# A change to a kernel

A Trainium2 kernel in raw Bass. Each change is traced through the code before it is run; then its result is given, and at the end why.

## The inputs

The reference program's inputs, by name, type and shape:

~~~text
x: float32 [16, 64, 256]
ctx_1024: float32 [16, 1601, 256]
L0_xattn_Wq: float32 [256, 256]
L0_xattn_bq: float32 [256]
L0_xattn_Wkv: float32 [256, 512]
L0_xattn_bkv: float32 [512]
L0_xattn_Wout: float32 [256, 256]
L0_xattn_bout: float32 [256]
L0_attn_w_qkv: float32 [256, 768]
L0_attn_w_out: float32 [256, 256]
L0_attn_b_out: float32 [256]
L0_ffn_gate_w: float32 [8, 256]
L0_ffn_w_gate: float32 [8, 256, 352]
L0_ffn_w_up: float32 [8, 256, 352]
L0_ffn_w_down: float32 [8, 352, 256]
L0_ffn_sw_gate: float32 [256, 704]
L0_ffn_sw_up: float32 [256, 704]
L0_ffn_sw_down: float32 [704, 256]
L1_xattn_W: float32 [256, 512]
L1_xattn_b: float32 [256]
L1_attn_mask: bool [4, 512]
L1_attn_W_qk: float32 [256, 1024]
L1_attn_W_v: float32 [256, 256]
L1_attn_W_out: float32 [256, 256]
L1_attn_b_out: float32 [256]
L1_attn_conv: float32 [8, 21]
L1_ffn_W1: float32 [8, 1024, 256]
L1_ffn_b1: float32 [8, 1024]
L1_ffn_W2: float32 [8, 256, 1024]
L1_ffn_b2: float32 [8, 256]
~~~

## The kernel

This version passes the check below. Parts that the changes do not touch are left out, as marked.

~~~python
import concourse.bass as bass
from concourse import mybir
from contextlib import ExitStack
f32 = mybir.dt.float32
f32r = mybir.dt.float32r
ALU = mybir.AluOpType
ACT = mybir.ActivationFunctionType
AX = mybir.AxisListType
P = 128
D = 256
CH = D // P
B, S = 16, 64
T = B * S // P
NK = 1601
NKP = NK + 1
# ... lines 16 to 20 left out
def ge(eng, sem, value):
    if isinstance(value, int) and value <= 0:
        return
    eng.wait_ge(sem, value)
RING = ("K", "V", "Q", "E", "W")
SCORES = ("mx", "st")
def xattn_phase(b, h, fill, chain, late):
    out, fill, late = [], list(fill), dict(late)
    for u in range(8):
        out.append(("mx", b, h, u))
        if fill and (u in (1, 3, 4, 6) or u >= 1 and len(fill) > 4):
            out.append(fill.pop(0))
    out += fill + chain[:2] + [("mt", b, h, 0)] + chain[2:3]
    for g in range(7):
        out.append(("st", b, h, g))
        if g == 0:
            out += chain[3:]
        if g >= 1:
            out.append(("pv", b, h, g - 1))
        out += late.get(g, [])
    return out + [("pv", b, h, 6)]
def xattn_order():
# ... lines 43 to 54 stand in the diff
CVCOLS = [(0, 800), (800, NKP)]
MXCOLS, MXN = [0, 400, 800, NK - 402], 402
DMAS_K, DMAS_Q = 12, 6
KROWS = 96 + 2 * 4
PIECE = NKP // 9
INIT_RAW, INIT_VALUES, INIT_ROWS, INIT_QUERIES, INIT_KEY_WEIGHTS = 1, 5, 7, 9, 10
TERMS = (0, 1, 0), (0, 0, 1)
def xattn_buffers(nc, ctx):
    sb = lambda n, s, d=f32: ctx.enter_context(nc.sbuf_tensor("xa_" + n, s, d))
    E = {
        "raw": sb("raw", [P, CH, NKP]),
        "KS": sb("keys", [KROWS, 8, NKP], f32r),
        "V": [sb(f"values{j}", [P, KT, VROW]) for j in range(2)],
        "wv": sb("wv", [P, CH, D]), "wk": sb("wk", [P, CH, D]),
# ... lines 69 to 75 stand in the diff
    sp.dma_start(X[:], w["x"].rearrange("(t p) n -> p t n", p=P)).then_inc(E["x_in"], 16)
    sp.dma_start(E["wk"][:], w["wk"]).then_inc(E["wk_in"], 16)
    for (lo, hi), landed in zip(CVCOLS, (E["raw_half"], E["raw_in"])):
        sp.dma_start(E["raw"][:, :, lo:min(hi, NK)], ctxT[0][:, :, lo:min(hi, NK)]).then_inc(landed, 16)
    sp.dma_start(consts[:], w["consts"]).then_inc(E["consts_in"], 16)
    sp.dma_start(E["wv"][:], w["wv"]).then_inc(E["wv_in"], 16)
    for n in ("wq", "bq", "bk", "bv", "wo"):
        sp.dma_start(E[n][:], w[n]).then_inc(E["w_in"], 16)
    sp.dma_start(E["bo"][:], w["bo"].rearrange("(a n) -> a n", a=1).to_broadcast([P, D])).then_inc(E["w_in"], 16)
def xattn_fill(nc, E):
    nc.gpsimd.memset(E["raw"][:, :, NK:NKP], 0.0).then_inc(E["init"], 1)
    for j in range(2):
        heads = E["V"][j][:, :, 0:H0 * VW].rearrange("p k (h s) -> p k h s", s=VW)
        nc.gpsimd.memset(heads[:, :, :, D0], 1.0).then_inc(E["init"], 1)
        nc.gpsimd.memset(E["V"][j][:, :, H0 * VW:VROW], 1.0).then_inc(E["init"], 1)
def xattn(nc, X, stats, lnT, consts, c, E, ln, w, csum):
    ctx = ExitStack()
    with ctx:
        sb = lambda n, s, d=f32: ctx.enter_context(nc.sbuf_tensor(n, s, d))
        sem = lambda n: ctx.enter_context(nc.semaphore(n))
        raw, KS, V, wo, bo = E["raw"], E["KS"], E["V"], E["wo"], E["bo"]
        wq, bq, bk, bvq = E["wq"], E["bq"], E["bk"], E["bv"]
        x_in, wk_in, wv_in, w_in, raw_in, init, rows_in = [E[n] for n in ("x_in", "wk_in", "wv_in", "w_in", "raw_in", "init", "rows_in")]
# ... lines 99 to 105 stand in the diff
        qtmp, qstage = sb("xa_qtmp", [P, 2, P]), sb("xa_qst", [P, 2, 2, P], f32r)
        PTN = 3
        PT = [sb(f"xa_pt{j}", [P, 2, 512]) for j in range(PTN)]
        o_sb = sb("xa_o", [P, 4, S])
        rec = sb("xa_rec", [P, 4, S])
        oN = sb("xa_on", [P, 4, P])
        mx = sb("xa_mx", [P, 4, 4])
# ... lines 113 to 116 left out
        wv = [sb(f"xa_wv{j}", [P, CH, D], f32r) for j in range(2)]
        SC = [ctx.enter_context(nc.psum_tensor(f"xa_sc{j}", [P, 2, 512], f32)) for j in range(2)]
        OP = [ctx.enter_context(nc.psum_tensor(f"xa_op{j}", [P, 512], f32)) for j in range(2)]
# ... lines 120 to 126 stand in the diff
        khi, klo = sem("xa_khi"), sem("xa_klo")
        kst_in = [sem(f"xa_kst_in{h}") for h in range(2)]
        q_in = [sem(f"xa_q_in{j}") for j in range(2)]
        sc_full = {k: sem(f"xa_{k}_full") for k in SCORES}
        mx_done, nm_done, mt_full, mrow = sem("xa_mx_done"), sem("xa_nm_done"), sem("xa_mt_full"), sem("xa_mrow")
        ex_done, pv_done, o_ev = sem("xa_ex_done"), sem("xa_pv_done"), sem("xa_o_ev")
        rec_done, on_done = sem("xa_rec_done"), sem("xa_on_done")
        stats_done = sem("xa_stats")
        qch = sem("xa_qch")
        order = xattn_order()
        ordinal, users = {}, {}
        for step in order:
# ... lines 139 to 147 left out
        def bank_before(step):
            users_ = users[RING if step[0] in RING else SCORES]
            n = users_.index(step)
# ... lines 151 to 156 stand in the diff
            def queries(t, j):
                for r in range(3):
                    for e in range(2):
                        sp.dma_start(QS[j][32 * r + 16 * e:32 * r + 16 * e + 16, :, e * S:(e + 1) * S].bitcast(f32),
# ... lines 161 to 170 stand in the diff
                        src.unsqueeze(1).to_broadcast([rows.stop - rows.start, 9 * (hi - lo), PIECE]))
# ... lines 172 to 187 stand in the diff
                    sp.wait_ge(sc_full["st"], nth(*step))
                    keys(b + 1, h)
                if k == "Q":
                    sp.wait_ge(init, INIT_QUERIES)
                    sp.wait_ge(free["Q"], nth(*step))
                    if b:
                        sp.wait_ge(sc_full["st"], nth("st", 2 * b - 2, 1, 6))
                    queries(b, 0)
                if (k, h, u) == ("mx", 0, 7) and b % 2 == 0:
                    if b:
                        sp.wait_ge(sc_full["st"], nth("st", b - 1, 1, 6))
                    queries(b // 2, 1)
        @block.gpsimd
        def _(pool):
            xattn_fill(nc, E)
            nc.gpsimd.memset(rec[0:8], 0.0).then_inc(init, 1)
            nc.gpsimd.memset(o_sb[0:8], 1.0).then_inc(init, 1)
            for j in range(2):
                nc.gpsimd.memset(QS[j][0:96].bitcast(f32), 0.0).then_inc(init, 1)
            pool.wait_ge(w_hi, 1)
            nc.gpsimd.tensor_tensor(wk[1][:], E["wk"][:], wk[0][:].bitcast(f32), ALU.subtract).then_inc(init, 1)
            for step in order:
# ... lines 210 to 216 stand in the diff
                    pool.wait_ge(hi_done, nth(*step) * 2)
                    lo, hi = CVCOLS[u]
                    nc.gpsimd.tensor_tensor(ctx_lo[:, :, lo:hi], raw[:, :, lo:hi],
                                            ctx_hi[:, :, lo:hi].bitcast(f32), ALU.subtract).then_inc(lo_done, 1)
                if k == "K":
                    lo, hi = KCOLS[u]
                    pool.wait_ge(khi, nth(*step))
                    nc.gpsimd.tensor_tensor(kstage[h][1][:, lo:hi], kraw[u % 2][:, 0:hi - lo],
                                            kstage[h][0][:, lo:hi].bitcast(f32), ALU.subtract).then_inc(klo, 1)
                if k == "E":
# ... lines 227 to 229 left out
                    nc.gpsimd.tensor_tensor(o_sb[:], o_sb[:], rec[:], ALU.mult).then_inc(on_done, 1)
                    pool.wait_ge(on_done, 2 * nth(*step) - 1)
                    nc.gpsimd.tensor_tensor(oN[:, :, (b % 2) * S:(b % 2 + 1) * S], o_sb[:],
                                            bvq[:].unsqueeze(2).to_broadcast([P, 4, S]), ALU.add).then_inc(on_done, 1)
        @block.scalar
        def _(act):
            act.wait_ge(wk_in, 16)
            nc.scalar.activation(wk[0][:], E["wk"][:], ACT.Copy).then_inc(w_hi, 1)
            act.wait_ge(var_done, 1)
            nc.scalar.activation(std[:], var[:], ACT.Sqrt).then_inc(std_done, 1)
            act.wait_ge(init, INIT_RAW)
            for (lo, hi), landed in zip(CVCOLS, (E["raw_half"], raw_in)):
                act.wait_ge(landed, 16)
                for ch in range(CH):
# ... lines 244 to 261 stand in the diff
                                         ACT.Identity, bias=bk[:, h:h + 1]).then_inc(free["K"], 1)
                    act.wait_ge(free["K"], nth(*step))
                    nc.scalar.activation(kstage[h][0][:, lo:hi], kr[:, 0:hi - lo], ACT.Copy).then_inc(khi, 1)
                elif k == "V":
# ... lines 266 to 270 left out
                    if u == 0 and b == 0:
                        act.wait_ge(init, INIT_VALUES)
                    vdst = V[b % 2][0:rows, 2 * u:2 * u + nt, 0:H0 * VW].rearrange("p k (h s) -> p k h s", s=VW)[:, :, :, 0:D0]
                    vsrc = PJ[bank(step)][0:rows, 0:nt * D].rearrange("p (k h s) -> p k h s", k=nt, s=D0)
                    for kk in range(nt):
                        ins = nc.scalar.activation(vdst[:, kk], vsrc[:, kk], ACT.Copy)
                    ins.then_inc(free["V"], 1)
                elif k == "st":
# ... lines 279 to 282 left out
                    nc.scalar.activation(PT[ptslot(step)][0:rows, 0:nt], SC[bank(step)][0:rows, 0:nt],
                                         ACT.Exp, scale=float(D0) ** -0.5).then_inc(ex_done, 1)
        @block.vector
        def _(dve):
            dve.wait_ge(x_in, 16)
            for t in range(T):
                nc.vector.bn_stats(stats[:, t], X[:, t]).then_inc(stat, 1)
            for t in range(T):
                dve.wait_ge(stat, t + 1)
                nc.vector.bn_aggr(mv[:, t], stats[:, t]).then_inc(stat, 1)
            dve.wait_ge(stat, 2 * T)
            nc.vector.tensor_scalar(var[:], mv[:, :, 1], 1e-5, None, ALU.add).then_inc(var_done, 1)
# ... lines 295 to 310 stand in the diff
                    if b == 0:
                        dve.wait_ge(init, INIT_RAW)
                    else:
                        dve.wait_ge(full["K"], nth("K", b - 1, 1, 2 * u + 1))
                        if u == 1:
# ... lines 316 to 321 stand in the diff
                    dve.wait_ge(sc_full["mx"], nth(*step))
                    if u == 0:
                        ge(dve, nm_done, nth("mt", b, h, 0) * 3 - 3)
                    nc.vector.tensor_reduce(mx[:, u // 2, 2 * (u % 2):2 * (u % 2) + 2],
                                            SC[bank(step)][:, :, 0:MXN], AX.X, ALU.max).then_inc(mx_done, 1)
                    if u == 7:
                        n0 = nth("mt", b, h, 0)
                        dve.wait_ge(mx_done, nth(*step))
                        nc.vector.tensor_reduce(nmx[:], mx[:], AX.X, ALU.max, negate=True).then_inc(nm_done, 1)
                        ge(dve, mt_full, n0 - 1)
                        dve.wait_ge(nm_done, n0 * 3 - 2)
                        nc.vector.tensor_copy(nm[:, :, 0], nmx[:]).then_inc(nm_done, 1)
                        dve.wait_ge(nm_done, n0 * 3 - 1)
                        nc.vector.tensor_tensor(nm[:, :, 1], nmx[:], nm[:, :, 0].bitcast(f32), ALU.subtract).then_inc(nm_done, 1)
                elif k == "mt":
                    dve.wait_ge(mt_full, nth(*step))
                    nc.vector.tensor_copy(QS[b % 2][96:KROWS, h::2, :],
# ... lines 339 to 344 stand in the diff
                    dve.wait_ge(qch, q0 * 2 - 1)
                    for j in range(2):
                        ge(dve, q_in[j], 16 * DMAS_Q * (q0 - 1))
                    nc.vector.tensor_copy(qstage[:, 0], qtmp[:]).then_inc(qch, 1)
                    dve.wait_ge(qch, q0 * 2)
                    nc.vector.tensor_tensor(qstage[:, 1], qtmp[:], qstage[:, 0].bitcast(f32), ALU.subtract).then_inc(free["Q"], 1)
                elif k == "E":
# ... lines 352 to 354 left out
                elif k == "W":
                    dve.wait_ge(full["W"], nth(*step))
                    dve.wait_ge(bo_added, T)
# ... lines 358 to 362 left out
                elif k == "pv" and u == 6:
                    dve.wait_ge(pv_done, nth(*step))
                    ge(dve, on_done, 2 * b)
                    nc.vector.tensor_copy(o_sb[:, 2 * h:2 * h + 2], OP[h][:, 0:2 * S].rearrange("p (a n) -> p a n", a=2)).then_inc(o_ev, 1)
        @block.tensor
# ... lines 368 to 380 stand in the diff
                    todo += [(l[0], r[0]), (l[0], r[1]), (l[1], r[0])]
                for n_, (l, r) in enumerate(todo):
                    last = mm(out, l, r, start=n_ == 0, stop=n_ == len(todo) - 1)
                return last
            def wait_bank(step):
# ... lines 386 to 389 left out
                pe.wait_ge({"mx": mx_done, "st": ex_done, "E": rec_done}.get(kind) or free[kind], nth(*before))
            for step in order:
                k, b, h, u = step
                if k in RING or k in SCORES:
# ... lines 394 to 401 stand in the diff
                    hs = slice(h * P, (h + 1) * P)
                    split_product(dst[:, 0:hi - lo], [(wk[0][:, ch, hs], wk[1][:, ch, hs]) for ch in range(CH)],
                                  [(ctx_hi[:, ch, lo:hi], ctx_lo[:, ch, lo:hi]) for ch in range(CH)]).then_inc(full["K"], 1)
                elif k == "V":
                    if (b, u) == (0, 0):
                        pe.wait_ge(wv_lo, 1)
                    for kk in range(2 if u < 6 else 1):
                        kt = 2 * u + kk
                        rows = P if kt < KT - 1 else KLAST
                        cs = slice(kt * P, kt * P + rows)
                        last = split_product(dst[0:rows, kk * D:(kk + 1) * D], [(ctx_hi[:, ch, cs], ctx_lo[:, ch, cs]) for ch in range(CH)],
                                             [(wv[0][:, ch, :], wv[1][:, ch, :]) for ch in range(CH)])
                    last.then_inc(full["V"], 1)
# ... lines 415 to 422 stand in the diff
                                      start=ch == 0, stop=ch == CH - 1)
                    last.then_inc(full["Q"], 1)
                elif k == "E":
                    pe.wait_ge(o_ev, nth(*step) * 2)
                    mm(dst[:, 0:4 * S], c["spread"][:], o_sb[:].rearrange("p a n -> p (a n)"), start=True, stop=True).then_inc(full["E"], 1)
                elif k == "W":
                    if u == 0:
                        pe.wait_ge(on_done, 2 * nth("E", 2 * b + 1, 0, 0))
                    for q in range(4):
# ... lines 432 to 439 stand in the diff
                    for kk in range(2):
                        lo = MXCOLS[2 * (u % 2) + kk]
                        last = mm(SC[bank(step)][:, kk, 0:MXN], QS[b % 2][0:96, pr, :], KS[0:96, pr, lo:lo + MXN], start=True, stop=True)
                    last.then_inc(sc_full["mx"], 1)
                elif k == "mt":
                    pe.wait_ge(nm_done, nth(*step) * 3)
                    ge(pe, o_ev, nth(*step) - 2)
                    mm(OP[h][96:KROWS, 0:P], nm[:].rearrange("p a r -> p (a r)").bitcast(f32), c["ident"][:],
                       start=True, stop=True, tile_position=(0, 96)).then_inc(mt_full, 1)
                elif k == "st":
                    if u == 0:
                        pe.wait_ge(rows_in, 16 * 5)
# ... lines 452 to 459 left out
                elif k == "pv":
# ... lines 461 to 472 left out
def stage_weights(nc, ctx, tag, sources, **shapes):
    W = {n: ctx.enter_context(nc.sbuf_tensor(f"{tag}_w_{n}", s, f32)) for n, s in shapes.items()}
    w_in = ctx.enter_context(nc.semaphore(f"{tag}_w_in"))
    return W, w_in, [(W[n][:], sources[n], w_in) for n in shapes]
LN_SEMS = ("stat", "var", "std", "norm", "tr", "ev_dve", "ev_act")
def layer_norm(nc, k, sems, X, stats, lnT, c, loads=(), also={}, y=None):
    ctx = ExitStack()
    with ctx:
        sb = lambda n, s, d=f32: ctx.enter_context(nc.sbuf_tensor(f"ln{k}_{n}", s, d))
        stat, var_done, std_done, norm, tr, ev_dve, ev_act = [sems[n] for n in LN_SEMS]
        s0, n0, t0 = k * (T + 1) + (T if k else 0), k * T, 4 * k
        a0 = s0 + (0 if k else T)
        mv = sb("mv", [P, T, 2])
        var, std, rstd = sb("var", [P, T]), sb("std", [P, T]), sb("rstd", [P, T])
        y = sb("y", [P, T, D]) if y is None else y
        PS = [ctx.enter_context(nc.psum_tensor(f"ln{k}_ps{j}", [P, 512], f32)) for j in range(4)]
        block = ctx.enter_context(nc.Block())
        @block.sync
        def _(sp):
# ... lines 492 to 494 left out
        def _(dve):
            if k == 0:
                for t in range(T):
                    nc.vector.bn_stats(stats[:, t], X[:, t]).then_inc(stat, 1)
            for t in range(T):
                if k == 0:
                    dve.wait_ge(stat, s0 + t + 1)
                nc.vector.bn_aggr(mv[:, t], stats[:, t]).then_inc(stat, 1)
            dve.wait_ge(stat, a0 + T)
            nc.vector.tensor_scalar(var[:], mv[:, :, 1], 1e-5, None, ALU.add).then_inc(var_done, 1)
            dve.wait_ge(std_done, k + 1)
            nc.vector.reciprocal(rstd[:], std[:]).then_inc(stat, 1)
            dve.wait_ge(stat, a0 + T + 1)
            for t in range(T):
                nc.vector.tensor_scalar(y[:, t], X[:, t], mv[:, t, 0:1], rstd[:, t:t + 1], ALU.subtract, ALU.mult).then_inc(norm, 1)
            for g in (1, 3):
                dve.wait_ge(tr, t0 + g + 1)
                nc.vector.tensor_copy(lnT[:, g % 2, (g // 2) * 512:(g // 2) * 512 + 512], PS[g][:]).then_inc(ev_dve, 1)
        @block.scalar
        def _(act):
            act.wait_ge(var_done, k + 1)
            nc.scalar.activation(std[:], var[:], ACT.Sqrt).then_inc(std_done, 1)
            if "act" in also:
                also["act"](act)
            for g in (0, 2):
                act.wait_ge(tr, t0 + g + 1)
                nc.scalar.activation(lnT[:, g % 2, (g // 2) * 512:(g // 2) * 512 + 512], PS[g][:], ACT.Copy).then_inc(ev_act, 1)
        @block.tensor
        def _(pe):
            for g in range(4):
                for a in range(4):
                    t = 4 * (g // 2) + a
                    pe.wait_ge(norm, n0 + t + 1)
                    last = nc.tensor.transpose(PS[g][:, a * P:(a + 1) * P], y[:, t, (g % 2) * P:(g % 2 + 1) * P], c["ident"])
                last.then_inc(tr, 1)
        @block.gpsimd
        def _(pool):
            if "pool" in also:
                also["pool"](pool)
def bias_row(nc, ctx, tag, source, w_in):
    row = ctx.enter_context(nc.sbuf_tensor(f"{tag}_brow", [P, D], f32))
    return row, [(row[:], source.rearrange("(a n) -> a n", a=1).to_broadcast([P, D]), w_in)]
def add_bias(nc, pool, X, row, w_in, loaded, added):
    pool.wait_ge(w_in, loaded)
    for t in range(T):
        nc.gpsimd.tensor_tensor(X[:, t], X[:, t], row[:], ALU.add).then_inc(added, 1)
ATTENTION_SEMS = ("ln_hi", "ln_lo", "w_hi", "w_lo", "pj", "pj_free", "v_free", "rot", "ones0", "ones1", "bias_added", "km_pool", "km_act", "v_in",
                  "s_full", "t_full", "o_full", "ot_full", "y_full", "mx", "sub", "exp", "t_ev", "rcp", "norm", "ot_ev", "y_ev", "stats")
def self_attention(nc, tag, sems, X, stats, lnT, c, W, w_in, bias, heads, dk, dv, mask, rope=False, conv_bias=None, loads=()):
# ... lines 544 to 548 left out
    with ctx:
        sb = lambda n, s, d=f32: ctx.enter_context(nc.sbuf_tensor(f"{tag}_{n}", s, d))
        sem = lambda n: ctx.enter_context(nc.semaphore(f"{tag}_{n}"))
# ... lines 552 to 554 left out
        WH, WL = [{n: sb(f"{x}_{n}", [P, CH, heads * dk], f32r) for n in names} for x in ("wh", "wl")]
# ... lines 556 to 562 left out
        mxt, rs = sb("mx", [P, heads]), sb("rs", [P, heads])
        oN, oT = sb("oN", [P, heads, dv]), sb("oT", [P, 2, P])
        bank = lambda n, k=1: ctx.enter_context(nc.psum_tensor(f"{tag}_{n}", [P, k, 512], f32))
# ... lines 566 to 570 left out
        ln_hi, ln_lo, w_hi, w_lo = [sems[n] for n in ("ln_hi", "ln_lo", "w_hi", "w_lo")]
# ... lines 572 to 575 left out
        mx_done, sub_done, exp_done = [sems[n] for n in ("mx", "sub", "exp")]
        t_ev, rcp_done, norm_done, ot_ev, y_ev = [sems[n] for n in ("t_ev", "rcp", "norm", "ot_ev", "y_ev")]
        if conv_bias is not None:
# ... lines 579 to 581 left out
            ext_done, ext_out, cb_in, bias_done = [sem(n) for n in ("ext_done", "ext_out", "cb_in", "bias")]
# ... lines 583 to 596 left out
        def projected(eng, half):
            eng.wait_ge(pj_free, T // 2 + half * (nproj // 2))
            if rope:
                eng.wait_ge(rot_done, half * (nproj // 4))
# ... lines 601 to 603 left out
        def zeros_and_ones(eng, e):
            rows_ = slice(e * S, (e + 1) * S)
            eng.memset(Vd[rows_, :, :, 1 - e, :], 0.0).then_inc(ones[e], 1)
            eng.memset(Vd[rows_, :, :, e, dv], 1.0).then_inc(ones[e], 1)
        @block.sync
        def _(sp):
            if conv_bias is not None:
                sp.dma_start(ext[:, E0:E0 + NPOS], conv).then_inc(cb_in, 16)
                sp.wait_ge(ext_done, 2)
                L = 2 * S - 1
                sp.dma_start(scratch.rearrange("h (r l) -> h r l", l=L), ext[:].unsqueeze(1).to_broadcast([heads, S, L])).then_inc(ext_out, 16)
# ... lines 615 to 621 left out
        def _(pe):
            mm = nc.tensor.matmul
            pe.wait_ge(w_in, loaded)
# ... lines 625 to 634 left out
            for m, (name, ch, g) in enumerate(order):
# ... lines 636 to 638 left out
                cs, ts = slice(ch * P, (ch + 1) * P), slice(g * 512, (g + 1) * 512)
# ... lines 640 to 663 left out
                    last = nc.tensor.transpose(TP[:, pr, :], Pr[:, 2 * pr:2 * pr + 2].rearrange("p e s -> p (e s)"), c["ident"])
# ... lines 665 to 679 left out
                    last = nc.tensor.transpose(OV[:, 1, k * P:(k + 1) * P], oN[:].rearrange("p h d -> p (h d)")[:, k * P:(k + 1) * P], c["ident"])
# ... lines 681 to 704 left out
        def _(pool):
            zeros_and_ones(nc.gpsimd, 0)
            pool.wait_ge(ones[0], 2)
            for m, name in enumerate(split_order):
                pool.wait_ge(w_hi, m + 1)
                nc.gpsimd.tensor_tensor(WL[name][:], W[name][:], WH[name][:].bitcast(f32), ALU.subtract).then_inc(w_lo, 1)
            add_bias(nc, pool, X, bias, w_in, loaded, bias_added)
            def place(t, j):
                tok = slice(t * P, (t + 1) * P)
                ge(pool, s_full, t - 1)
                for r in range(EA, RH):
                    for ch in range(NCH):
                        nc.gpsimd.tensor_tensor(Km[j][:, ch, :, r, :], KTt[:, ch, tok].rearrange("p (b s) -> p b s", b=2),
                                                mask[:, r:r + 1].unsqueeze(1).to_broadcast([P, 2, S]),
                                                ALU.mult).then_inc(km_pool, 1)
# ... lines 720 to 727 left out
        def _(dve):
# ... lines 729 to 744 left out
            turns = 0
# ... lines 746 to 799 left out
        def _(act):
# ... lines 801 to 858 left out
def expert_buffers(nc, ctx, w):
    sb = lambda n, s: ctx.enter_context(nc.sbuf_tensor(f"moe_{n}", s, f32))
# ... lines 861 to 864 left out
    w_in = ctx.enter_context(nc.semaphore("moe_w_in"))
    XG, YG = [nc.dram_tensor(f"moe_{n}", (NT * P, D), f32, kind="Internal").ap() for n in ("slots_in", "slots_out")]
# ... lines 867 to 872 left out
def shared_splits(nc, ctx, buffers, rows_done):
    _, _, _, gu_raw, dn_raw, w_in, loaded, _, _, _ = buffers
    gu = [[ctx.enter_context(nc.sbuf_tensor(f"moe_gu{j}{k}", [P, CH, 2, FE], f32r)) for k in range(2)] for j in range(2)]
    dn = [[ctx.enter_context(nc.sbuf_tensor(f"moe_dn{j}{k}", [P, 3, D], f32r)) for k in range(2)] for j in range(2)]
    hi, lo = [ctx.enter_context(nc.semaphore(f"moe_w_{n}")) for n in ("hi", "lo")]
    parts = ((gu[0], gu_raw[0]), (dn[0], dn_raw[0]), (gu[1], gu_raw[1]), (dn[1], dn_raw[1]))
    def high(act):
        act.wait_ge(w_in, loaded)
        for part, raw in parts:
            nc.scalar.activation(part[0][:], raw, ACT.Copy).then_inc(hi, 1)
    def low(pool, n):
        part, raw = parts[n]
        pool.wait_ge(hi, n + 1)
        nc.gpsimd.tensor_tensor(part[1][:], raw, part[0][:].bitcast(f32), ALU.subtract).then_inc(lo, 1)
    def first(pool):
        pool.wait_ge(*rows_done)
        low(pool, 0)
    return gu, dn, lo, low, {"act": high, "pool": first}
# ... lines 891 to 901 left out
def experts(nc, tag, X, y, stats, lnT, c, buffers, splits):
    ctx = ExitStack()
    with ctx:
        sb = lambda n, s, d=f32: ctx.enter_context(nc.sbuf_tensor(f"{tag}_{n}", s, d))
        sem = lambda n: ctx.enter_context(nc.semaphore(f"{tag}_{n}"))
        ex, gate, mc, _, _, w_in, loaded, XG, YG, last_experts = buffers
        gu, dn, w_lo, low_part, _ = splits
# ... lines 909 to 959 left out
        def _(sp):
# ... lines 961 to 974 left out
        def _(pe):
# ... lines 976 to 1032 left out
                        last = nc.tensor.transpose(XP[:, q, :], XS[i % NXS][:, q * P:(q + 1) * P], c["ident"])
# ... lines 1034 to 1050 left out
                        last = nc.tensor.transpose(HP[:, f, :], h32[i % 2][:, f * P:(f + 1) * P], c["ident"])
# ... lines 1052 to 1060 left out
        def _(act):
# ... lines 1062 to 1097 left out
        def _(pool):
# ... lines 1099 to 1119 left out
        def _(dve):
# ... lines 1121 to 1185 left out
            def multiplied(step):
# ... lines 1187 to 1199 left out
                V.tensor_tensor(h32[(j - 1) % 2][rows, cols], sg[(j - 1) % 2][rows, cols], GU[(j - 1) % 2][rows, 1, cols], ALU.mult).then_inc(mul_done, 1)
            def lower_part(n):
# ... lines 1202 to 1205 left out
                V.tensor_tensor(h[1][0:hi - lo, f, s_], h32[(nth("su", 1, n) - 1) % 2][0:hi - lo], h[0][0:hi - lo, f, s_].bitcast(f32),
                                ALU.subtract).then_inc(hlo_done[1], 1)
            for k in range(CH):
                dve.wait_ge(ln_hi, k + 1)
                V.tensor_tensor(lnL[:, k], lnT[:, k], lnH[:, k].bitcast(f32), ALU.subtract).then_inc(ln_lo, 1)
# ... lines 1211 to 1254 left out
def context_means(nc, csum, mean, wide, mean_done, wide_done):
    def add_parts(pool):
        nc.gpsimd.tensor_tensor(mean[:], csum[:, :, 0], csum[:, :, 1], ALU.add).then_inc(mean_done, 1)
    def widen(act):
        act.wait_ge(mean_done, 1)
        for k in range(CH):
            nc.scalar.activation(wide[:, k], mean[:, k].unsqueeze(2).to_broadcast([P, B, S]), ACT.Copy, scale=1.0 / NK).then_inc(wide_done, 1)
    return {"pool": add_parts, "act": widen}
def mean_context(nc, tag, X, stats, lnT, W, w_in, bias, wide, wide_done):
    ctx = ExitStack()
    with ctx:
        sem = lambda n: ctx.enter_context(nc.semaphore(f"{tag}_{n}"))
        PS = [ctx.enter_context(nc.psum_tensor(f"{tag}_ps{j}", [P, 512], f32)) for j in range(2)]
        full, read, bias_added, stats_done = [sem(n) for n in ("full", "read", "bias_added", "stats")]
        block = ctx.enter_context(nc.Block())
        @block.gpsimd
        def _(pool):
            add_bias(nc, pool, X, bias, w_in, 16 * 3, bias_added)
        @block.tensor
        def _(pe):
            pe.wait_ge(w_in, 16 * 3)
# ... lines 1276 to 1285 left out
        def _(dve):
# ... lines 1287 to 1297 left out
def grouped_ffn(nc, tag, X, lnT, c, w, W, w_in, out):
    ctx = ExitStack()
    with ctx:
        sb = lambda n, s, d=f32: ctx.enter_context(nc.sbuf_tensor(f"{tag}_{n}", s, d))
        sem = lambda n: ctx.enter_context(nc.semaphore(f"{tag}_{n}"))
# ... lines 1303 to 1308 left out
        b_in = sem("b_in")
        h_full, h_ev, y_full, y_ev = sem("h_full"), sem("h_ev"), sem("y_full"), sem("y_ev")
        r_done, out_done = sem("r_done"), [sem(f"out_done{j}") for j in range(2)]
        block = ctx.enter_context(nc.Block())
        @block.sync
        def _(sp):
            sp.dma_start(b1[:], w["b1"]).then_inc(b_in, 16)
            for t in range(NG, T):
                sp.wait_ge(y_full, t - NG + 1)
                sp.wait_ge(r_done, t - NG + 1)
                for dst, src in group_loads(w, W[t % NG], t):
                    sp.dma_start(dst, src).then_inc(w_in[t % NG], 16)
        @block.tensor
        def _(pe):
            mm = nc.tensor.matmul
            for t in range(T):
                j, wj = t % 2, t % NG
                pe.wait_ge(w_in[wj], (t // NG + 1) * 48)
                for g in range(2):
                    ge(pe, h_ev, t * 2 + (g - 3))
                    for f in range(4):
                        for k in range(CH):
                            last = mm(HP[2 * j + g][:, f, :], w1[wj][:, k, (4 * g + f) * P:(4 * g + f + 1) * P], lnT[:, k, t * P:(t + 1) * P],
# ... lines 1332 to 1340 left out
        def _(dve):
# ... lines 1342 to 1355 left out
        def _(act):
# ... lines 1357 to 1361 left out
CONST = {"ident": P, "spread": P, "cos": S, "sin": S, "lower": NE * NE, "quarter": 4}
H1, DQK1, DV1 = 8, 64, 32
def program(nc, a, out):
    ctx = ExitStack()
    with ctx:
        sb = lambda n, s, d=f32: ctx.enter_context(nc.sbuf_tensor(n, s, d))
        X = sb("X", [P, T, D])
        stats = sb("stats", [P, T, 6])
        lnT = sb("lnT", [P, CH, T * P])
        consts = sb("consts", [P, sum(CONST.values())])
        csum = sb("csum", [P, CH, 2, B])
        ln = {n: ctx.enter_context(nc.semaphore(f"ln_{n}")) for n in LN_SEMS}
# ... lines 1374 to 1379 left out
        E = xattn_buffers(nc, xa_parts)
        names = {k: a["xa_" + k] for k in ("wq", "bq", "wk", "bk", "wv", "bv", "wo", "bo")}
        xattn(nc, X, stats, lnT, consts, c, E, ln, names | {k: a[k] for k in ("x", "consts", "ctxT")}, csum)
        xa_parts.close()
        later = ctx.enter_context(ExitStack())
        moe_stack = ExitStack()
        moe = {k: a["moe_" + k] for k in ("gate", "sgu", "sdown", "ex", "consts", "zero")}
        expert_parts, expert_loads = expert_buffers(nc, moe_stack, moe)
        with ExitStack() as parts:
            wide = [P, CH, H0 * D0]
            W, w_in, loads = stage_weights(nc, parts, "sa", {k: a["sa_" + k] for k in ("q", "qr", "k", "kr", "v", "o")},
                                           q=wide, qr=wide, k=wide, kr=wide, v=[P, CH, 2, P], o=[P, 2, D])
            row, row_load = bias_row(nc, parts, "sa", a["sa_bo"], w_in)
            layer_norm(nc, 1, ln, X, stats, lnT, c, loads=loads + row_load)
            self_attention(nc, "sa", att, X, stats, lnT, c, W, w_in, row, H0, D0, D0, c["quarter"], rope=True, loads=expert_loads)
        y = moe_stack.enter_context(nc.sbuf_tensor("moe_y", [P, T, D], f32))
        splits = shared_splits(nc, moe_stack, expert_parts, (ln["norm"], 3 * T))
        layer_norm(nc, 2, ln, X, stats, lnT, c, also=splits[4], y=y)
        experts(nc, "moe", X, y, stats, lnT, c, expert_parts, splits)
        moe_stack.close()
        wide = [P, CH, H1 * DQK1]
        W_sb, w_in_sb, loads_sb = stage_weights(nc, later, "sb", {k: a["sb_" + k] for k in ("q", "k", "v", "o")},
# ... lines 1402 to 1410 left out
        with ExitStack() as parts:
# ... lines 1412 to 1414 left out
            layer_norm(nc, 3, ln, X, stats, lnT, c, loads=loads_mc + row_load_mc + loads_sb + row_load_sb,
                       also=context_means(nc, csum, mean, spread, mean_done, wide_done))
            mean_context(nc, "mc", X, stats, lnT, W_mc, w_in_mc, row_mc, spread, wide_done)
# ... lines 1418 to 1420 left out
        layer_norm(nc, 4, ln, X, stats, lnT, c, also={"pool": attention_sems_cleared})
        scratch = nc.dram_tensor("bias_scratch", (H1, S * (2 * S - 1)), f32, kind="Internal").ap()
        self_attention(nc, "sb", att, X, stats, lnT, c, W_sb, w_in_sb, row_sb, H1, DQK1, DV1, None,
                       conv_bias=(a["sb_conv"], scratch), loads=gf_loads)
        layer_norm(nc, 5, ln, X, stats, lnT, c)
        grouped_ffn(nc, "gf", X, lnT, c, gf_dram, gf_W, gf_in, out)
def shape_constants():
# ... lines 1428 to 1436 left out
    parts = {
        "ident": np.eye(P),
# ... lines 1439 to 1451 left out
def kernel(**inputs):
# ... lines 1453 to 1468 left out
    w_q, w_k, w_v = np.split(i["L0_attn_w_qkv"], 3, axis=1)
# ... lines 1470 to 1479 left out
    W = i["L1_xattn_W"]
# ... lines 1481 to 1517 left out
~~~

## The check

Each version is built for the chip and then run in the instruction-level simulator with its race detector on. The run must end, and the outputs must be finite and agree with the reference within bounds. A version can fail by a data race, a semaphore race, a deadlock, NaN or inf, wrong values, a read of memory that it has not written, or a refusal by the build. The simulator fills memory that was never written with NaN and refuses most reads of bytes that still belong to an earlier tile.

## Change 1, to the kernel above

~~~diff
--- before.py
+++ after.py
@@ -43,12 +43,14 @@
     K = lambda b, h: [("K", b, h, u) for u in range(4)] if b < B else []
     V = lambda b, lo, hi: [("V", b, 0, u) for u in range(lo, hi)] if b < B else []
     split = lambda b: [("cv", b, 0, u) for u in range(2)] if b < B else []
-    o = split(0) + K(0, 0)[:2] + [("Q", 0, 0, 0)] + K(0, 0)[2:] + V(0, 0, 4) + K(0, 1) + V(0, 4, 7) + split(1)
+    turns = [("L", 0, 0, u) for u in range(2)]
+    o = turns[:1] + split(0) + K(0, 0)[:2] + [("Q", 0, 0, 0)] + K(0, 0)[2:] + turns[1:] + V(0, 0, 4) + K(0, 1) + V(0, 4, 7) + split(1)
     for b in range(B):
         queries = {2: [("Q", b // 2 + 1, 0, 0)]} if b % 2 and b + 1 < B else {}
+        sums = {2 + u: [("cs", 1, 0, u)] for u in range(2)} if b == 0 else {}
         e = [("E", b - 1, 0, 0)] if b else []
         w = [("W", b // 2 - 1, 0, u) for u in range(2)] if b and b % 2 == 0 else []
-        o += xattn_phase(b, 0, K(b + 1, 0), V(b + 1, 0, 4), {1: e} | queries)
+        o += xattn_phase(b, 0, K(b + 1, 0), V(b + 1, 0, 4), {1: e} | queries | sums)
         o += xattn_phase(b, 1, K(b + 1, 1) + w, V(b + 1, 4, 7), {1: split(b + 2)[:1], 4: split(b + 2)[1:]})
     return o + [("E", B - 1, 0, 0)] + [("W", T - 1, 0, u) for u in range(2)]
 KCOLS = [(0, 400), (400, 800), (800, 1200), (1200, NKP)]
@@ -69,7 +71,7 @@
         "wq": sb("wq", [P, CH, D]), "bq": sb("bq", [P, 2]), "bk": sb("bk", [P, CH]),
         "bv": sb("bv", [P, 4]), "wo": sb("wo", [P, 4, D]), "bo": sb("bo", [P, D]),
     }
-    for n in ("x_in", "consts_in", "wv_in", "wk_in", "raw_in", "raw_half", "w_in", "init", "rows_in"):
+    for n in ("keys_in", "x_in", "consts_in", "wv_in", "wk_in", "raw_in", "raw_half", "w_in", "init", "rows_in"):
         E[n] = ctx.enter_context(nc.semaphore("xa_" + n))
     return E
 def xattn_loads(sp, E, w, X, consts, ctxT):
@@ -99,7 +101,7 @@
         ctxT = w["ctxT"]
         stat, var_done, std_done, norm, tr, ev_dve, ev_act = [ln[n] for n in LN_SEMS]
         mv = sb("xa_mv", [P, T, 2])
-        var, std, rstd = sb("xa_var", [P, T]), sb("xa_std", [P, T]), sb("xa_rstd", [P, T])
+        var, std, rstd, shift = [sb("xa_" + n, [P, T]) for n in ("var", "std", "rstd", "shift")]
         ctx_hi, ctx_lo = sb("xa_ctx_hi", [P, CH, NKP], f32r), sb("xa_ctx_lo", [P, CH, NKP], f32r)
         kstage = [[sb(f"xa_kst_{n}{h}", [P, NKP], f32r) for n in ("hi", "lo")] for h in range(2)]
         QS = [sb(f"xa_queries{j}", [KROWS, 8, P], f32r) for j in range(2)]
@@ -120,7 +122,7 @@
         PJ = [ctx.enter_context(nc.psum_tensor(f"xa_pj{j}", [P, 512], f32)) for j in range(2)]
         LNP = [SC[g // 2][:, g % 2, :] for g in range(4)]
         y = [PT[t // 4][:].rearrange("p k n -> p (k n)")[:, t % 4 * D:(t % 4 + 1) * D] for t in range(T)]
-        w_hi, wv_lo, bo_added = [sem("xa_" + n) for n in ("w_hi", "wv_lo", "bo_added")]
+        w_hi, wv_lo, bo_added, norm_act = [sem("xa_" + n) for n in ("w_hi", "wv_lo", "bo_added", "norm_act")]
         hi_done, lo_done, csum_done = sem("xa_hi_done"), sem("xa_lo_done"), sem("xa_csum_done")
         full = {k: sem(f"xa_{k}_full") for k in RING}
         free = {k: sem(f"xa_{k}_free") for k in RING if k != "E"}
@@ -151,6 +153,10 @@
             return users_[n - 2] if n >= 2 else None
         def ptslot(step):
             return (nth(*step) - 1) % PTN
+        def keys_landed(eng, b, h):
+            if (b, h) == (0, 0):
+                eng.wait_ge(E["keys_in"], 16 * DMAS_K // 2)
+            eng.wait_ge(kst_in[h], 16 * (DMAS_K * (b + 1) - (0 if h else DMAS_K // 2)))
         block = ctx.enter_context(nc.Block())
         @block.sync
         def _(sp):
@@ -161,10 +167,10 @@
                                      qstage[64 * e:64 * e + 64, TERMS[1][r], :, j * S:(j + 1) * S].bitcast(f32)).then_inc(q_in[j], 16)
             def keys(b, h):
                 sp.wait_ge(klo, nth("K", b, h, 3))
-                for r in range(3):
-                    for q in range(4):
+                for q in range(4):
+                    for r in range(3):
                         sp.dma_start(KS[32 * r:32 * r + 32, 2 * q + h, :].bitcast(f32),
-                                     kstage[h][TERMS[0][r]][32 * q:32 * q + 32].bitcast(f32)).then_inc(kst_in[h], 16)
+                                     kstage[h][TERMS[0][r]][32 * q:32 * q + 32].bitcast(f32)).then_inc(E["keys_in"] if (b, h) == (0, 0) and q < 2 else kst_in[h], 16)
             def constant_rows(tile, rows, lo, hi):
                 src = tile[0:rows.stop - rows.start].rearrange("p a n -> p (a n)")[:, 0:PIECE]
                 return (KS[rows, lo:hi].rearrange("p s (m n) -> p (s m) n", n=PIECE).bitcast(f32),
@@ -172,16 +178,15 @@
             xattn_loads(sp, E, w, X, consts, ctxT)
             sp.wait_ge(init, INIT_ROWS)
             sp.dma_start(*constant_rows(rec, slice(96, KROWS), 0, 8)).then_inc(rows_in, 16)
+            sp.wait_ge(rows_in, 16)
+            for a in range(4):
+                sp.dma_start(*constant_rows(o_sb, slice(96 + 2 * a, 98 + 2 * a), 2 * a, 2 * a + 2)).then_inc(rows_in, 16)
             for step in order:
                 k, b, h, u = step
                 if (k, u) == ("cv", 1) and b + 1 < B:
                     sp.wait_ge(csum_done, nth(*step) * 2)
                     sp.wait_ge(lo_done, nth(*step))
                     sp.dma_start(raw[:, :, 0:NK], ctxT[b + 1]).then_inc(raw_in, 16)
-                    if b == 0:
-                        sp.wait_ge(rows_in, 16)
-                        for a in range(4):
-                            sp.dma_start(*constant_rows(o_sb, slice(96 + 2 * a, 98 + 2 * a), 2 * a, 2 * a + 2)).then_inc(rows_in, 16)
                 if step in (("K", 0, 0, 3), ("K", 0, 1, 3)):
                     keys(0, h)
                 if (k, u) == ("st", 6) and b + 1 < B:
@@ -210,7 +215,8 @@
                 k, b, h, u = step
                 if step == ("mx", 0, 0, 0):
                     pool.wait_ge(w_in, 16 * 6)
-                    pool.wait_ge(norm, T)
+                    pool.wait_ge(norm, T // 2)
+                    pool.wait_ge(norm_act, T // 2)
                     for t in range(T):
                         nc.gpsimd.tensor_tensor(X[:, t], X[:, t], bo[:], ALU.add).then_inc(bo_added, 1)
                 if k == "cv":
@@ -244,18 +250,22 @@
                     nc.scalar.activation(ctx_hi[:, ch, lo:hi], raw[:, ch, lo:hi], ACT.Copy).then_inc(hi_done, 1)
             act.wait_ge(wv_in, 16)
             nc.scalar.activation(wv[0][:], E["wv"][:], ACT.Copy).then_inc(w_hi, 1)
-            for g in (0, 2):
-                act.wait_ge(tr, g + 1)
-                nc.scalar.activation(lnT[:, 0, (g // 2) * 512:(g // 2) * 512 + 512], LNP[g], ACT.Copy).then_inc(ev_act, 1)
-            act.wait_ge(w_in, 16 * 6)
-            act.wait_ge(wv_lo, 1)
+            act.wait_ge(stat, 2 * T + 2)
+            for t in range(T // 2, T):
+                nc.scalar.activation(y[t], X[:, t], ACT.Identity, bias=shift[:, t:t + 1], scale=rstd[:, t:t + 1]).then_inc(norm_act, 1)
             for step in order:
                 k, b, h, u = step
+                if k == "L":
+                    act.wait_ge(tr, 2 * u + 1)
+                    nc.scalar.activation(lnT[:, 0, u * 512:u * 512 + 512], LNP[2 * u], ACT.Copy).then_inc(ev_act, 1)
+                if step == ("K", 0, 0, 0):
+                    act.wait_ge(w_in, 16 * 6)
+                    act.wait_ge(wv_lo, 1)
                 if k == "K":
                     lo, hi = KCOLS[u]
                     act.wait_ge(full["K"], nth(*step))
                     if u == 0 and b:
-                        act.wait_ge(kst_in[h], 16 * DMAS_K * b)
+                        keys_landed(act, b - 1, h)
                     kr = kraw[u % 2]
                     ge(act, klo, nth(*step) - 2)
                     nc.scalar.activation(kr[:, 0:hi - lo], PJ[bank(step)][:, 0:hi - lo],
@@ -295,16 +305,16 @@
             dve.wait_ge(std_done, 1)
             nc.vector.reciprocal(rstd[:], std[:]).then_inc(stat, 1)
             dve.wait_ge(stat, 2 * T + 1)
-            for t in range(T):
+            nc.vector.scalar_tensor_tensor(shift[:], mv[:, :, 0], -1.0, rstd[:], ALU.mult, ALU.mult).then_inc(stat, 1)
+            for t in range(T // 2):
                 nc.vector.tensor_scalar(y[t], X[:, t], mv[:, t, 0:1], rstd[:, t:t + 1], ALU.subtract, ALU.mult).then_inc(norm, 1)
             dve.wait_ge(w_hi, 2)
             nc.vector.tensor_tensor(wv[1][:], E["wv"][:], wv[0][:].bitcast(f32), ALU.subtract).then_inc(wv_lo, 1)
-            for g in (1, 3):
-                dve.wait_ge(tr, g + 1)
-                nc.vector.tensor_copy(lnT[:, 1, (g // 2) * 512:(g // 2) * 512 + 512], LNP[g]).then_inc(ev_dve, 1)
-            dve.wait_ge(w_in, 16 * 6)
             for step in order:
                 k, b, h, u = step
+                if k == "L":
+                    dve.wait_ge(tr, 2 * u + 2)
+                    nc.vector.tensor_copy(lnT[:, 1, u * 512:u * 512 + 512], LNP[2 * u + 1]).then_inc(ev_dve, 1)
                 if k == "cv":
                     lo, hi = CVCOLS[u]
                     dve.wait_ge(raw_in if b or u else E["raw_half"], 16 * (b + 1))
@@ -316,6 +326,8 @@
                             dve.wait_ge(full["V"], nth("V", b - 1, 0, 6))
                         for ch in range(CH):
                             nc.vector.tensor_copy(ctx_hi[:, ch, lo:hi], raw[:, ch, lo:hi]).then_inc(hi_done, 1)
+                if k == "cs" or k == "cv" and b != 1:
+                    lo, hi = CVCOLS[u]
                     for ch in range(CH):
                         nc.vector.tensor_reduce(csum[:, ch, u, b:b + 1], raw[:, ch, lo:hi], AX.X, ALU.add).then_inc(csum_done, 1)
                 elif k == "mx":
@@ -339,6 +351,8 @@
                                           OP[h][96:KROWS, 0:P].unsqueeze(1).to_broadcast([KROWS - 96, 4, P])).then_inc(mrow, 1)
                 elif k == "Q":
                     q0 = nth(*step)
+                    if b == 0:
+                        dve.wait_ge(w_in, 16 * 6)
                     dve.wait_ge(full["Q"], q0)
                     nc.vector.tensor_tensor(qtmp[:], PJ[bank(step)][:, 0:2 * P].rearrange("p (h n) -> p h n", h=2),
                                             bq[:].unsqueeze(2).to_broadcast([P, 2, P]), ALU.add).then_inc(qch, 1)
@@ -368,13 +382,13 @@
         def _(pe):
             mm = nc.tensor.matmul
             pe.wait_ge(E["consts_in"], 16)
-            for g in range(4):
-                for a in range(4):
-                    t = 4 * (g // 2) + a
-                    pe.wait_ge(norm, t + 1)
-                    last = nc.tensor.transpose(LNP[g][:, a * P:(a + 1) * P], y[t][:, g % 2 * P:(g % 2 + 1) * P], c["ident"])
-                last.then_inc(tr, 1)
-            pe.wait_ge(init, INIT_KEY_WEIGHTS)
+            def turns(half):
+                for g in (2 * half, 2 * half + 1):
+                    for a in range(4):
+                        t = 4 * half + a
+                        pe.wait_ge(norm_act if half else norm, a + 1)
+                        last = nc.tensor.transpose(LNP[g][:, a * P:(a + 1) * P], y[t][:, g % 2 * P:(g % 2 + 1) * P], c["ident"])
+                    last.then_inc(tr, 1)
             def split_product(out, lh, rh):
                 todo = []
                 for l, r in zip(lh, rh):
@@ -394,8 +408,12 @@
                     wait_bank(step)
                 if k in RING:
                     dst = PJ[bank(step)]
-                if k == "K":
+                if k == "L":
+                    turns(u)
+                elif k == "K":
                     lo, hi = KCOLS[u]
+                    if step == ("K", 0, 0, 0):
+                        pe.wait_ge(init, INIT_KEY_WEIGHTS)
                     if u in (0, 2) and h == 0:
                         pe.wait_ge(hi_done, nth("cv", b, 0, u // 2) * 2)
                         pe.wait_ge(lo_done, nth("cv", b, 0, u // 2))
@@ -415,8 +433,8 @@
                 elif k == "Q":
                     if b == 0:
                         pe.wait_ge(w_in, 16 * 6)
-                        pe.wait_ge(ev_act, 2)
-                        pe.wait_ge(ev_dve, 2)
+                        pe.wait_ge(ev_act, 1)
+                        pe.wait_ge(ev_dve, 1)
                     for half in range(2):
                         for ch in range(CH):
                             last = mm(dst[:, half * P:(half + 1) * P], wq[:, ch, half * P:(half + 1) * P], lnT[:, ch, b * P:(b + 1) * P],
@@ -432,8 +450,13 @@
                         last = mm(dst[:, 0:P], oN[:, q], wo[:, q, u * P:(u + 1) * P], start=q == 0, stop=q == 3)
                     last.then_inc(full["W"], 1)
                 elif k == "mx":
+                    if step == ("mx", 0, 0, 0):
+                        pe.wait_ge(ev_act, 2)
+                        pe.wait_ge(ev_dve, 2)
+                        pe.wait_ge(E["keys_in"], 16 * DMAS_K // 2)
+                    if u == (4 if step[:3] == ("mx", 0, 0) else 0):
+                        keys_landed(pe, b, h)
                     if u == 0:
-                        pe.wait_ge(kst_in[h], 16 * DMAS_K * (b + 1))
                         if h == 0:
                             pe.wait_ge(q_in[b % 2], 16 * DMAS_Q * (b // 2 + 1))
                     pr = 2 * (u // 2) + h
~~~

### Trace

1. Hunks in order.
- Order: adds ("L",0,0,0/1) and ("cs",1,0,0/1) steps.
- Buffers: new semaphore `keys_in`.
- xattn: new tile `shift` [128, 8], 32 bytes per partition; new semaphore `norm_act`; new helper `keys_landed`.
- SP: `keys` loops q before r, and six DMAs of keys(0,0) signal `keys_in`. The four `o_sb` constant-row DMAs move ahead of the step loop.
- Pool: waits on `norm` 4 and `norm_act` 4 before adding `bo` to X.
- ACT: normalises t=4..7 after `stat` 18; the `lnT` evacuation moves into "L"; `w_in` and `wv_lo` waits move to K(0,0,0).
- DVE: writes `shift` with an extra `stat` increment; normalises t=0..3 only; evacuates in "L"; batch 1 context sums move to "cs"; `w_in` wait moves to Q b=0.
- PE: transposes become `turns(half)`; waits `INIT_KEY_WEIGHTS`, `ev_*` are moved, and a wait on `keys_in` is added.

2. Keys. keys(0,0) issues q=0,1 for r=0..2, six DMAs, so `keys_in` reaches 96 = `16 * DMAS_K // 2`. The other six take `kst_in[0]` to 96, and the helper asks 16*(12-6)=96. For b=1, h=0 it asks 16*(24-6)=288, and 96+192=288 arrive. h=1 keeps 192 per batch. mx(0,0,0..3) uses `pr = 2 * (u // 2) + h`, that is slots 0 and 2, written by q=0,1. u=4 reads slot 4 and first calls `keys_landed`. ACT's refill of `kstage` for b=1 calls `keys_landed(act, 0, h)`, covering both semaphores. This closes.

3. Constant rows. `INIT_ROWS` = 7 counts raw, four V memsets, `rec` and `o_sb`. `sp.wait_ge(rows_in, 16)` orders the four overlapping writes after the `rec` write. `rows_in` reaches 80, which st u=0 waits for (`16 * 5`). Pool's memsets depend on no later SP instruction, so no cycle arises.

4. Context sums. `csum_done` holds 4 after batch 0. At ("cv",1,0,1) SP waits for 8, supplied only by cs at g=2,3 of phase (0,0). Could SP be holding something DVE needs before then? Both keys(0,h) and queries(0,0) precede this wait in the order. queries(0,1) and keys(1,0) come later and serve batch 1. DVE's own `raw_in` 32 wait in cv batch 1 precedes the cs reads, and the batch 2 load waits for the sums. The `late` dictionary has `queries` only for odd b, so key 2 is not overwritten. No deadlock here.

5. L steps and banks. `turns(0)` fills SC[0], `turns(1)` SC[1]. `tr` runs 1,2,3,4; ACT waits 1 then 3, DVE waits 2 then 4. Q b=0 uses columns 0..127 of `lnT`, covered by `ev_act` 1 and `ev_dve` 1; mx(0,0,0) waits both at 2 before SC is overwritten. Later Q steps stand after that wait. `norm` gives 4 for half 0 and `norm_act` 4 for half 1, matching `a + 1`. The PT slots that hold y are first overwritten by Exp after `sc_full["st"]`, which follows the transposes on PE.

6. Normalisation on ACT. `shift` = -mean*rstd is written after `stat` 17 (reciprocal) and its own increment makes 18; ACT waits `stat, 2 * T + 2` = 18. `scale=rstd`, `bias=shift` are [128,1] fp32 operands, which the Trainium skill's ScalarE page permits. Identity(rstd*x + shift) equals the old expression. Pool's X update waits for both halves' readers. DVE's `bq` read waits `w_in` at Q b=0. Inside this function all closes.

7. Do the semaphores `stat` and `norm` have users after this function? `ln` is made once in `program`, passed to `xattn` and then to `layer_norm(nc, 1, ln, ...)`. There `s0 = k * (T + 1) + (T if k else 0)`, giving 17 for k=1, and `n0 = k * T` = 8. These are absolute counts carried over from xattn: before the change xattn left `stat` at 8+8+1=17 and `norm` at 8. Now it leaves `stat` at 8+8+1+1=18 and `norm` at 4. The diff does not touch `layer_norm`. A hidden clear after xattn would contradict the passing version, whose k=1 waits start at 17 and 8.

8. `stat` in layer_norm 1, with a0=17. Eight `bn_aggr` take it from 18 to 26. `dve.wait_ge(stat, a0 + T)` asks 25, reached when aggr 0..6 have finished. Next is `tensor_scalar(var[:], mv[:, :, 1], ...)`, which reads mv column t=7 while aggr 7, the instruction directly before it, has not been waited for. Does being on one queue order them? The Trainium skill's VectorE page says the drain does not make a same-engine read-after-write safe. So nothing orders aggr 7's write of mv[:,7] and this read. The kernel's habit of waiting between dependent DVE instructions fits that.

9. The next pair has the same shortage. `dve.wait_ge(stat, a0 + T + 1)` asks 26, already reached when aggr 7 finishes; the reciprocal would make 27. The first `tensor_scalar(y[:, t], ..., rstd[:, t:t + 1])` therefore reads `rstd` without waiting for the reciprocal that writes it. The `std_done` wait stands before the reciprocal and does not cover it. This is a second unordered read-after-write.

10. `norm` in layer_norm 1. DVE adds eight, from 4 to 12. PE waits `norm, n0 + t + 1`: 9, 10, 11, 12 for t=0..3 in g=0 and g=1, all met. At g=2, t=4 it asks 13, and nothing raises `norm` past 12 in this block. DVE's g=3 evacuation waits `tr` and ACT's g=2 waits `tr`, so the block cannot end. That is a certain hang, but later than the reads in steps 8 and 9, since PE's first wait already needs five normalised tiles.

11. Ranking. Work inside the cross-attention holds. Two carried counts are broken in layer_norm 1: one extra `stat` increment and four missing `norm` increments. In program order, the reads of `mv` and `rstd` without a completed wait come first, and the race detector should stop there. If it accepted DVE queue order, the run would then hang at `norm` 13. The forecast is a data race on `mv` in layer_norm 1, with the deadlock as the alternative.

Verdict before the run: it fails with a data race (chance of passing: 2 in 100).

### Result

The version failed with a data race.

~~~text
RaceCondition: Single-core race (core 0)
READ(ln1_mv) without proper synchronization with prior op WRITE(ln1_mv) which is DVE instruction #638, but this READ is only synchronized with DVE instructions through #637.
Prior Instruction I-13131 : DVE BNStatsAggregate out=[dt.float32@ln1_mv_set+14:[[16, 128], [1, 2]]] in=[dt.float32@stats_set+42:[[48, 128], [1, 6]]]  update:S[ln_stat]++1
Current Instruction I-13133 : DVE TensorScalarPtr wait:S[ln_stat]>=25 out=[dt.float32@ln1_var_set:[[8, 128], [1, 8]]] in=[dt.float32@ln1_mv_set+1:[[16, 128], [2, 8]], 0.00001] op0=AluOpType.add reverse0=False op1=AluOpType.bypass reverse1=False apply_transpose=False is_tensor_scalar_addr=False is_scalar_tensor_tensor=False is_tensor_tensor_scan=False negate_second_output=False  update:S[ln_var]++1
~~~

## Trying a fix

Steps 7 and 8 found this fault. DVE #638 is the last `bn_aggr`, writing `ln1_mv` at +14; the read, I-13133, waits `S[ln_stat]>=25`, which covers only through #637. The extra `shift` increment shifted that count. Steps 9 and 10 hold; `ln["norm"]` at `3 * T` in `program` is short too.

~~~diff
--- before.py
+++ after.py
@@ -504,5 +504,5 @@
         sb = lambda n, s, d=f32: ctx.enter_context(nc.sbuf_tensor(f"ln{k}_{n}", s, d))
         stat, var_done, std_done, norm, tr, ev_dve, ev_act = [sems[n] for n in LN_SEMS]
-        s0, n0, t0 = k * (T + 1) + (T if k else 0), k * T, 4 * k
+        s0, n0, t0 = k * (T + 1) + (T + 1 if k else 0), k * T - (T // 2 if k else 0), 4 * k
         a0 = s0 + (0 if k else T)
         mv = sb("mv", [P, T, 2])
@@ -1417,5 +1417,5 @@
             self_attention(nc, "sa", att, X, stats, lnT, c, W, w_in, row, H0, D0, D0, c["quarter"], rope=True, loads=expert_loads)
         y = moe_stack.enter_context(nc.sbuf_tensor("moe_y", [P, T, D], f32))
-        splits = shared_splits(nc, moe_stack, expert_parts, (ln["norm"], 3 * T))
+        splits = shared_splits(nc, moe_stack, expert_parts, (ln["norm"], 3 * T - T // 2))
         layer_norm(nc, 2, ln, X, stats, lnT, c, also=splits[4], y=y)
         experts(nc, "moe", X, y, stats, lnT, c, expert_parts, splits)
~~~

For k=1 the bases become 18 and 4, so the waits ask 26 after eight `bn_aggr`, 27 after the reciprocal and `norm` 5 to 12. Each later layer adds 9 and 8, as the formulas do. After layer 2 `norm` is 20, which the expert split now asks. No memory or semaphore is added. The remaining risk is a left-out line that uses an old `norm` or `stat` count, or a later fault that the race hid. Chance of passing: 91 in 100.

The patched version passed the check.

The run confirms that the two edited lines together let the whole program pass; the patched version was not run on a chip. The patch cures the fault: the wait before `var` again needs all eight `bn_aggr`, the one before `y` needs the `reciprocal`, and `norm` covers each tile. It adds no order to the cross-attention and gives up no part of the change. No run tested the `stat` base, the `norm` base or the `shared_splits` edit alone. The printed code shows no further place to mend.

## Why change 1 failed

The deciding rule is that queue order alone does not make a read safe from a write by the instruction directly before it on the Vector engine; here the code takes the order from the wait on `stat`, which must count the writer. The Trainium skill's VectorE page says that the drain between two such instructions does not order them and reports stale reads measured on trn2 for pairs of this kind, so a chip can read stale values here. Before the change, the bases in `layer_norm` equalled what `xattn` left in `stat` and `norm`, so each wait counted its own writer. The shortage on `norm` is a second fault, whose rule is that a wait above all that can still arrive never ends; no run showed that hang, but it follows from the code's counts.

The trace in hindsight. The forecast was right. Step 7 found the carried counts and step 8 turned the first into the reported pair. The result settles step 8's question whether one queue orders the two instructions for the checker: it does not. Step 9's read of `rstd` and step 10's hang were not reached by the failing run. Step 7 inferred from the passing version that nothing clears `ln` in between; the message's early wait and the pass of the patched version, whose bases start at the carried counts, agree.

To carry over. When a change adds, moves or removes an increment on a semaphore passed in from outside the function, recount the absolute values that every later user of it waits for, here `s0`, `a0` and `n0` in `layer_norm` and the count handed to `shared_splits`.
